# A change to a kernel

A Trainium2 kernel in Tile. Each change is traced through the code before it is run; then its result is given, and at the end why.

## The inputs

From the reference program:

~~~python
kernel_name = 'mk_gnn_preln_d1_gnn_r8_e6f850'
def setup_inputs(seed: int=0):
    np.random.seed(seed)
    _w = jnp.asarray
    def _rec_inputs():
        import jax
        import jax.numpy as jnp
        _gk = jax.random.key(seed)
        x = -0.000202 + 1 * jax.random.normal(jax.random.fold_in(_gk, 1), (12500, 128), jnp.float32)
        _s = jax.random.randint(jax.random.fold_in(_gk, 2), (200000,), 0, 12500, jnp.int32)
        _d = jax.random.randint(jax.random.fold_in(_gk, 3), (200000,), 0, 12500, jnp.int32)
        _loop = jnp.arange(12500, dtype=jnp.int32)
        src = jnp.concatenate([_s, _d, _loop])
        dst = jnp.concatenate([_d, _s, _loop])
        _o = jnp.argsort(dst, stable=True)
        src = src[_o]
        dst = dst[_o]
        edge_attr_20 = -8.62073e-06 + 0.999901 * jax.random.normal(jax.random.fold_in(_gk, 12), (412500, 20), jnp.float32)
        edge_weight = jax.random.uniform(jax.random.fold_in(_gk, 13), (412500,), jnp.float32, 0.0, 0.999999)
        return (x, src, dst, edge_attr_20, edge_weight)
    x, src, dst, edge_attr_20, edge_weight = _rec_inputs()
    def _L0_gnn_setup():
        import jax, jax.numpy as jnp
        import numpy as np
        N_ATOMS = 6250
        N_EDGES = 200000
        N_ATOM_BASIS = 128
        N_RBF = 20
        N_FILTERS = 128
        LOG2 = 0.6931471805599453
        def ssp(x):
            return jax.nn.softplus(x) - LOG2
        key = jax.random.key(seed)
        ks = jax.random.split(key, 16)
        x = jax.random.normal(ks[0], (N_ATOMS, N_ATOM_BASIS), dtype=jnp.float32)
        f_ij = jax.random.normal(ks[1], (N_EDGES, N_RBF), dtype=jnp.float32)
        rcut_ij = jax.random.uniform(ks[2], (N_EDGES,), dtype=jnp.float32)
        idx_i = jnp.sort(jax.random.randint(ks[3], (N_EDGES,), 0, N_ATOMS))
        idx_j = jax.random.randint(ks[4], (N_EDGES,), 0, N_ATOMS)
        s = lambda fi: 1.0 / np.sqrt(fi)
        W_in2f = jax.random.normal(ks[5], (N_ATOM_BASIS, N_FILTERS), dtype=jnp.float32) * s(N_ATOM_BASIS)
        W_f1 = jax.random.normal(ks[6], (N_RBF, N_FILTERS), dtype=jnp.float32) * s(N_RBF)
        b_f1 = jnp.zeros((N_FILTERS,), dtype=jnp.float32)
        W_f2 = jax.random.normal(ks[7], (N_FILTERS, N_FILTERS), dtype=jnp.float32) * s(N_FILTERS)
        b_f2 = jnp.zeros((N_FILTERS,), dtype=jnp.float32)
        W_o1 = jax.random.normal(ks[8], (N_FILTERS, N_ATOM_BASIS), dtype=jnp.float32) * s(N_FILTERS)
        b_o1 = jnp.zeros((N_ATOM_BASIS,), dtype=jnp.float32)
        W_o2 = jax.random.normal(ks[9], (N_ATOM_BASIS, N_ATOM_BASIS), dtype=jnp.float32) * s(N_ATOM_BASIS)
        b_o2 = jnp.zeros((N_ATOM_BASIS,), dtype=jnp.float32)
        return {'x': x, 'f_ij': f_ij, 'rcut_ij': rcut_ij, 'idx_i': idx_i, 'idx_j': idx_j, 'W_in2f': W_in2f, 'W_f1': W_f1, 'b_f1': b_f1, 'W_f2': W_f2, 'b_f2': b_f2, 'W_o1': W_o1, 'b_o1': b_o1, 'W_o2': W_o2, 'b_o2': b_o2}
    _L0_gnn_all = _L0_gnn_setup()
    _L0_gnn_in = {k: v for k, v in _L0_gnn_all.items() if k in ('W_in2f', 'W_f1', 'b_f1', 'W_f2', 'b_f2', 'W_o1', 'b_o1', 'W_o2', 'b_o2')}
    del _L0_gnn_all
    return {'x': x, 'src': src, 'dst': dst, 'edge_attr_20': edge_attr_20, 'edge_weight': edge_weight, 'L0_gnn_W_in2f': _L0_gnn_in['W_in2f'], 'L0_gnn_W_f1': _L0_gnn_in['W_f1'], 'L0_gnn_b_f1': _L0_gnn_in['b_f1'], 'L0_gnn_W_f2': _L0_gnn_in['W_f2'], 'L0_gnn_b_f2': _L0_gnn_in['b_f2'], 'L0_gnn_W_o1': _L0_gnn_in['W_o1'], 'L0_gnn_b_o1': _L0_gnn_in['b_o1'], 'L0_gnn_W_o2': _L0_gnn_in['W_o2'], 'L0_gnn_b_o2': _L0_gnn_in['b_o2']}
~~~

## The kernel

This version passes the check below. Parts that the changes do not touch are left out, as marked.

~~~python
from contextlib import ExitStack
import concourse.bass as bass
import concourse.tile as tile
from concourse import mybir
from concourse.ap import dram_disjoint_views
from concourse.masks import make_identity
from concourse._compat import with_exitstack
F32 = mybir.dt.float32
BF16 = mybir.dt.bfloat16
F16 = mybir.dt.float16
I32 = mybir.dt.int32
AF = mybir.ActivationFunctionType
ALU = mybir.AluOpType
PSUM = bass.MemoryType.PSUM
P = 128
TG = 16
CH = 512
NCHUNK = TG * P // CH
QT = CH // P
SEGS = (88, 44, 30, 14, 14, 8, 4)
XK = 300
RW = P + 1
VIEWS = 16
BG = 8
ZR = 8
ZN = 1
WR = 32
BACK = 8
UT = 6
BIG = float(1 << 11)
EPS = 1e-5
FIRST = 64
NEAR = 2 * P
def ceil_div(a, b):
    return -(-a // b)
# ... lines 36 to 56 left out
):
    nc = tc.nc
    N, D = x.shape
    NG, _, RBF, _ = f_t.shape
    NT = NG * TG
    assert D == P and src_t.shape == (P, NT)
    NTILE = ceil_div(N, P)
    SUMT = ceil_div(N + P, P)
    parts = next(n for n in range(3, SUMT + 1) if SUMT % n == 0)
    const = ctx.enter_context(tc.tile_pool(name="const", bufs=1))
    NBLK = NTILE
    NFLAG = 6 * len(SEGS) + 9
    QB = QT * NBLK
    assert sum(SEGS) == NG
    NCH = ceil_div(n_edges, CH)
    class Segment:
        def __init__(self, k):
            self.g0 = sum(SEGS[:k])
            self.c0 = self.g0 * NCHUNK
            self.c1 = min((self.g0 + SEGS[k]) * NCHUNK, NCH)
            own = [c * CH * N // n_edges for c in (self.c0, self.c1)]
            self.b0 = max(0, own[0] - P // 2) // (P * BG) * BG
            self.b1 = min(NBLK, ceil_div(own[1] + P // 2, P * BG) * BG)
            mean = ((self.c1 - self.c0) * CH - (own[1] - own[0])) / QT * P / N
            self.T = int(ceil_div(2 * (2 * mean + 4 * (2 * mean) ** 0.5), P))
            def low(m):
                return max(0, int(m - 5 * m ** 0.5)) // ZR * ZR
            self.low = low(mean)
            self.low_last = low(mean * (N % P or P) / P)
            self.rows = self.row(NBLK)
            self.table = tc.dram_tile([self.rows, RW], F32, name=f"slots{k}")
            self.views = dram_disjoint_views(self.table[:, :], VIEWS + 1)
            self.clears = []
            self.cleared = self.c0 + (self.c1 - self.c0) // 2 if k == 0 else self.c0
        def tiles(self, b):
            return self.T + (self.b0 <= b < self.b1)
        def row(self, b):
            return (b * self.T + min(max(b - self.b0, 0), self.b1 - self.b0)) * P
    def sbuf(name, shape, dtype=F32):
        return const.tile(shape, dtype, name=name)
    def spread(t, n):
        return t[:, None, :].to_broadcast([t.shape[0], n, P])
    QN = QT * P
    NQ = ceil_div(N, QN)
    NC = NG * NCHUNK
    NPART = ceil_div(NC, P)
    WP = 3 * WR
# ... lines 104 to 118 left out
    before = sbuf("before", [P, P])
# ... lines 120 to 123 left out
    after = sbuf("after", [P, P], F16)
# ... lines 125 to 136 left out
    ln = ctx.enter_context(tc.tile_pool(name="ln", bufs=2))
    state = ctx.enter_context(tc.tile_pool(name="state", bufs=1))
    early_room = state.tile([P, NTILE * P], F32, name="early_room", tag="agg")
# ... lines 140 to 146 left out
    def early_row(k):
        return early_room[0:1, rows_at + k * NC:rows_at + (k + 1) * NC]
    first = early_row(0).bitcast(I32)
    base, last_w, strays, kept_in = (early_row(k) for k in range(1, 5))
    def load_x(q):
        n = min(QT, NTILE - q * QT)
        full = min(n, N // P - q * QT)
        xb = ln.tile([P, QT, P], F32, name="xb")
        if full < n:
            nc.vector.memset(xb[:, full:n, :], 0.0)
            nc.sync.dma_start(xb[:N % P, full, :], x[q * QN + full * P:N, :])
        if full:
            nc.sync.dma_start(xb[:, :full, :], x[q * QN:q * QN + full * P, :]
                              .rearrange("(c p) f -> p c f", p=P))
        return xb
    def first_load(i):
        h = heads[i]
        nc.sync.dma_start(first[:, h], dst_c[h, 0:1].rearrange("c o -> o c"))
    def bounds(i, engine):
        h = heads[i]
        c0 = h.start
        while c0 < h.stop:
            t = table_of[c0]
            c1 = next((c for c in range(c0, h.stop) if table_of[c] != t), h.stop)
            engine.memset(base[:, c0:c1], float(tables[t][0]))
            engine.memset(last_w[:, c0:c1], float(tables[t][1] - WR))
            c0 = c1
            yield
    def shift(i):
        h = heads[i]
        nc.vector.tensor_sub(strays[:, h], first[:, h], base[:, h])
        nc.vector.tensor_scalar(kept_in[:, h], strays[:, h], 0.0, None, op0=ALU.max)
        nc.vector.tensor_tensor(kept_in[:, h], kept_in[:, h], last_w[:, h], op=ALU.min)
        nc.vector.tensor_copy(shifts[i], kept_in[:, h])
        nc.vector.tensor_tensor(strays[:, h], strays[:, h], kept_in[:, h], op=ALU.not_equal)
        nc.vector.tensor_reduce(bad[:, NFLAG - 1 - i:NFLAG - i], strays[:, h],
                                axis=mybir.AxisListType.X, op=ALU.max)
    def part_load(k):
        c0, n = parts_c[k]
        nc.sync.dma_start(dc[k][:n, :], dst_c[c0:c0 + n, :])
    def relative(k):
        n = parts_c[k][1]
        d0 = ln.tile([P, 1], F32, name="d0")
        nc.vector.tensor_copy(d0[:n, :], dc[k][:n, 0:1])
        nc.vector.tensor_scalar(rel[:n, k, :], dc[k][:n, :], d0[:n, :], None, op0=ALU.subtract)
    def rel_store(k):
        c0, n = parts_c[k]
        nc.sync.dma_start(rel_d[c0:c0 + n, :], rel[:n, k, :])
    def ranges(psum):
        ends = ln.tile([P, 2, NPART], F32, name="ends", bufs=1)
# ... lines 197 to 205 left out
        worst = ln.tile([P, 1], F32, name="worst_rel", bufs=1)
        nc.vector.tensor_reduce(worst, ends, axis=mybir.AxisListType.XY, op=ALU.max)
        nbad = psum.tile([P, QT, P], F32, name="nbad", tag="acc")[:1, 0, :1]
        nc.tensor.matmul(nbad, worst, ones, start=True, stop=True)
        nc.vector.tensor_copy(bad[:, NFLAG - 3:NFLAG - 2], nbad)
    def constants():
# ... lines 212 to 222 left out
        for _ in bounds(0, nc.gpsimd):
# ... lines 224 to 243 left out
        for t in range(QT):
            nc.vector.memset(turn[:, :, t:t + 1], -1.0 if t % 2 else 1.0)
        nc.vector.tensor_scalar(prow_i, prow_i, 7, None, op0=ALU.logical_shift_right)
        nc.vector.tensor_copy(prow, prow_i)
        nc.vector.scalar_tensor_tensor(after, ident, BIG, after, op0=ALU.mult, op1=ALU.add)
        nc.vector.tensor_scalar(rest_of, after, -1.0, 1.0, op0=ALU.mult, op1=ALU.add)
    def biases(psum):
        nc.vector.tensor_scalar(nbf1, bf1, -1.0, None, op0=ALU.mult)
        b12 = psum.tile([P, QT, P], F32, name="b12", tag="acc")[:, 0, :]
        nc.tensor.matmul(b12, bf1.to_broadcast([P, P]), wf2, start=True, stop=True)
        nc.vector.tensor_add(bf12, b12, bf2)
    def late_loads():
        nc.sync.dma_start(wo1, w_o1)
        nc.sync.dma_start(wo2, w_o2)
        nc.sync.dma_start(bo1, b_o1[:, None])
        nc.sync.dma_start(bo2, b_o2[None, :].to_broadcast([P, P]))
    def late_biases(psum):
        nc.vector.tensor_scalar(nbo1, bo1, -1.0, None, op0=ALU.mult)
        b12 = psum.tile([P, QT, P], F32, name="b12_out", tag="acc")[:, 0, :]
        nc.tensor.matmul(b12, bo1.to_broadcast([P, P]), wo2, start=True, stop=True)
        nc.vector.tensor_add(bo2, b12, bo2)
    early = {}
    quads = []
    def make_h(q, psum):
        n = min(QT, NTILE - q * QT)
        xb = early.pop(q, None)
        if xb is None:
            xb = load_x(q)
            for _ in range(3):
                yield
        st = ln.tile([P, QT, 6], F32, name="st")
        mv = ln.tile([P, QT, 2], F32, name="mv")
        for i in range(n):
            nc.vector.bn_stats(st[:, i, :], xb[:, i, :])
            nc.vector.bn_aggr(mv[:, i, :], st[:, i, :])
        rs = ln.tile([P, QT], F32, name="rs")
        nc.scalar.activation(rs[:, :n], mv[:, :n, 1], AF.Ln, bias=eps)
        nc.scalar.activation(rs[:, :n], rs[:, :n], AF.Exp, scale=-0.5)
        yield
        ve = ln.tile([P, QT], F32, name="ve")
        nc.vector.tensor_scalar(ve[:, :n], mv[:, :n, 1], EPS, -0.5, op0=ALU.add, op1=ALU.mult)
        r2 = ln.tile([P, QT], F32, name="r2")
# ... lines 286 to 289 left out
        for i in range(n):
            nc.vector.tensor_scalar(xb[:, i, :], xb[:, i, :], mv[:, i, 0:1], rs[:, i:i + 1],
                                    op0=ALU.subtract, op1=ALU.mult)
        yield
        xps = psum.tile([P, QT, P], F32, name="xps", tag="acc")
        for i in range(n):
            nc.tensor.transpose(xps[:, i, :], xb[:, i, :], ident)
        xT = ln.tile([P, QT, P], F32, name="xT")
        nc.scalar.activation(xT[:, :n, :], xps[:, :n, :], AF.Relu)
        yield
        hps = psum.tile([P, QT, P], F32, name="hps", tag="acc")
        for i in range(n):
            nc.tensor.matmul(hps[:, i, :], xT[:, i, :], win, start=True, stop=True)
        hb = ln.tile([P, QT, 3, P], BF16, name="hb")
        nc.scalar.activation(hb[:, :n, 0, :], hps[:, :n, :], AF.Copy)
        yield
        nc.vector.tensor_sub(hps[:, :n, :], hps[:, :n, :], hb[:, :n, 0, :])
        nc.scalar.activation(hb[:, :n, 1, :], hps[:, :n, :], AF.Copy)
        yield
        nc.vector.tensor_sub(hb[:, :n, 2, :], hps[:, :n, :], hb[:, :n, 1, :])
        for (b, rows), table in zip(tables, h3_t):
            lo = max(0, b - q * QN) // P
            hi = min(n, (b + rows - q * QN) // P)
            if lo < hi:
                r = q * QN + lo * P - b
# ... lines 315 to 317 left out
                if b + rows == QN:
                    yield
            if q == NQ - 1:
                for r in range(NTILE * P - b, rows, P):
                    if r >= 0:
                        nc.sync.dma_start(table[r:r + P, :], none)
        nc.sync.dma_start(
            h3[q * QN:q * QN + n * P, :].rearrange("(c p) f -> p c f", p=P),
            hb[:, :n, :, :].rearrange("p c k f -> p c (k f)"))
        yield
    def softplus_parts(a, r, z, bias):
        nc.scalar.activation(a, z, AF.Abs, bias=bias)
        nc.scalar.activation(r, z, AF.Relu, bias=bias)
    def softplus_end(a, r):
        softplus_logs(a)
        nc.vector.tensor_add(r, r, a)
    def softplus_logs(a):
        nc.scalar.activation(a, a, AF.Exp, scale=-1.0)
        nc.scalar.activation(a, a, AF.Ln, bias=half, scale=0.5)
    def x_pieces(t0, n):
        n0 = t0 * P
        full = min(n, N // P - t0)
        rest = N - n0 - full * P if full < n else 0
        pieces = []
        if full:
            pieces.append((P, slice(0, full), slice(n0, n0 + full * P)))
        if rest:
            pieces.append((rest, slice(full, n), slice(n0 + full * P, N)))
        return pieces
    def x_load(xo, pieces):
        for p, cs, rows in pieces:
            nc.sync.dma_start(xo[:p, cs, :], x[rows, :].rearrange("(c p) f -> p c f", p=p))
    def x_bias(xo, pieces, engine=nc.vector, b=bo2):
        for p, cs, rows in pieces:
            xi = xo[:p, cs, :]
            engine.tensor_add(xi, xi, spread(b[:p, :], xi.shape[1]))
    def finish(t0, n, sT, quad, psum, z, xo=None, bank=("v", 3)):
        pieces = x_pieces(t0, n)
        if xo is None:
            xo = quad.tile([P, QT, P], F32, name="xo", bufs=6)
# ... lines 358 to 361 left out
        a_n = quad.tile([P, 2, CH], F32, name="a_out", tag="a", bufs=2)[:, 0, :n * P]
        r_n = quad.tile([P, 2, CH], F32, name="r_out", tag="r", bufs=3)[:, 0, :n * P]
        nc.scalar.activation(a_n, z, AF.Abs, bias=bo1)
        softplus_logs(a_n)
        yield
        nc.vector.scalar_tensor_tensor(r_n, z, nbo1, a_n, op0=ALU.max, op1=ALU.add)
        yield
        v = psum.tile([P, QT, P], F32, name="v_out", tag=bank[0], bufs=bank[1])
        for i in range(n):
            nc.tensor.matmul(v[:, i, :], r_n[:, i * P:(i + 1) * P], wo2, start=True, stop=True)
        yield
        for p, cs, rows in pieces:
            xi = xo[:p, cs, :]
            nc.vector.tensor_add(xi, xi, v[:p, cs, :])
        yield
        for p, cs, rows in pieces:
            nc.sync.dma_start(out[rows, :].rearrange("(c p) f -> p c f", p=p), xo[:p, cs, :])
    def anyway(edge, quad, psum):
        none = edge.tile([P, SUMT // parts * P], F32, name="none", bufs=1)
# ... lines 381 to 384 left out
        with tc.For_i(0, NG, 1) as g:
            f = edge.tile([P, CH], F32, name="f")
# ... lines 387 to 390 left out
            for name, t in (("src", src_t), ("dst", dst_t)):
                e = edge.tile([P, TG], I32, name=name)
                nc.sync.dma_start(e, t[:, bass.ds(g * TG, TG)])
                ends.append(e)
            rcut = edge.tile([P, TG], F32, name="rcut")
            nc.sync.dma_start(rcut, rcut_t[:, bass.ds(g * TG, TG)])
            src = edge.tile([P, TG], F32, name="src_f")
            nc.vector.tensor_copy(src, ends[0])
            a = edge.tile([P, NCHUNK, CH], F32, name="a")
            r = edge.tile([P, NCHUNK, CH], F32, name="r")
            for c in range(NCHUNK):
                z = psum.tile([P, 2, CH], F32, name="z")[:, 0, :]
# ... lines 403 to 406 left out
            count = edge.tile([P, TG], F32, name="count")
            other = edge.tile([P, TG], F32, name="other")
            row = edge.tile([P, TG], I32, name="row")
            for t in range(TG):
                c, i = divmod(t, QT)
                nodes = psum.tile([P, P], F32, name="nodes")
                nc.tensor.transpose(nodes, src[:, t:t + 1].to_broadcast([P, P]), ident)
                same = quad.tile([P, P], F32, name="same")
                nc.vector.tensor_scalar(same, nodes, src[:, t:t + 1], rcut[:, t:t + 1],
                                        op0=ALU.is_equal, op1=ALU.mult)
                mark = quad.tile([P, P], F32, name="mark")
# ... lines 418 to 426 left out
                near = quad.tile([P, 3, P], BF16, name="near")
# ... lines 428 to 430 left out
                v = psum.tile([P, P], F32, name="v", bufs=3)
                nc.tensor.matmul(v, r[:, c, i * P:(i + 1) * P], wf2, start=True, stop=True)
                hg = quad.tile([P, P], F32, name="hg")
                nc.vector.tensor_add(hg, near[:, 1, :], near[:, 2, :])
                nc.vector.tensor_add(hg, hg, near[:, 0, :])
                m = quad.tile([P, P], F32, name="m")
                nc.vector.tensor_add(m, v, bf2)
                nc.vector.tensor_mul(m, m, hg)
                acc = psum.tile([P, P], F32, name="acc")
                nc.tensor.matmul(acc, same, m, start=True, stop=True)
                o = quad.tile([P, P], F32, name="o")
# ... lines 442 to 445 left out
        for t0 in range(0, NTILE, QT):
            n = min(QT, NTILE - t0)
            o = quad.tile([P, QT, P], F32, name="s_out")
            nc.sync.dma_start(o[:, :n, :], sums[t0 * P:(t0 + n) * P, :].rearrange("(c p) f -> p c f", p=P))
            tps = psum.tile([P, QT, P], F32, name="t_out", tag="nodes")
            for i in range(n):
                nc.tensor.transpose(tps[:, i, :], o[:, i, :], ident)
            sT = quad.tile([P, QT, P], F32, name="sT")
            nc.scalar.activation(sT[:, :n, :], tps[:, :n, :], AF.Copy)
            z = psum.tile([P, 2, CH], F32, name="z_out", tag="z")[:, 0, :]
            for _ in finish(t0, n, sT[:, :n, :].rearrange("p c f -> p (c f)"), quad, psum, z):
                pass
    with tc.tile_pool(name="edge", bufs=2) as edge, tc.tile_pool(
        name="quad", bufs=3
    ) as quad, tc.tile_pool(name="psum", bufs=1, space=PSUM) as psum, tc.tile_pool(name="state_ps", bufs=1, space=PSUM) as state_ps:
        NB = 2
        SB = 8
        kept = {}
        free = state_ps.tile([P, CH], F32, name="free")[:, :QB]
        free_v = free.rearrange("p (t b) -> p t b", b=NBLK)
        numbers = state_ps.tile([P, CH], F32, name="numbers")
        count_ps, bo2_ps = numbers[:, :P], numbers[:, P:2 * P]
        def clear(seg):
            todo = []
            def put(b, e, low):
                half = seg.tiles(b) * P // 2
                v = seg.views[VIEWS][seg.row(b):seg.row(e), :].rearrange(
                    "(r c) f -> r (c f)", c=half)
                for q in range(0, 2 * (e - b), P):
                    n = min(P, 2 * (e - b) - q)
                    for r in range(low, half - low, ZN * ZR):
                        w = min(ZN * ZR, half - low - r)
                        todo.append((
                            v[q:q + n, r * RW:(r + w) * RW].rearrange("r (k f) -> r k f", f=ZR * RW),
                            zero[:n, None, :].to_broadcast([n, w // ZR, ZR * RW])))
            full = (NBLK - 1) // BG * BG
            for b, e in ((0, seg.b0), (seg.b0, min(seg.b1, full)), (seg.b1, full)):
                if b < e:
                    put(b, e, seg.low)
            for b in range(full, NBLK):
                low = seg.low if b < NBLK - 1 else seg.low_last
                half = seg.tiles(b) * P // 2
                n = (half - 2 * low) // ZR
                for r in range(2):
                    r0 = seg.row(b) + r * half + low
                    todo.append((seg.views[VIEWS][r0:r0 + n * ZR, :]
                                 .rearrange("(q c) f -> q (c f)", c=ZR), zero[:n, :]))
            return todo
        puts = []
        def behind(inst, k, i):
            if k - BACK >= 0:
                tc.add_manual_dep(inst.ins, puts[(k - BACK) * QT + i],
                                  mybir.DependencyInfo(mybir.DependencyClass.Sync,
                                                       mybir.DependencyReason.DATA),
                                  reason="pace of the scatters")
        class Group:
            def __init__(self, g):
# ... lines 503 to 505 left out
                if g % NB == 0:
                    f = edge.tile([P, NB, CH], F32, name="f")
# ... lines 508 to 513 left out
                if i % SB == 0:
                    w = min(SB, ceil_div(self.seg.c1, NCHUNK) - g) * TG
                    cols = slice(g * TG, g * TG + w)
                    src_i = edge.tile([P, SB * TG], I32, name="src_i")
                    nc.sync.dma_start(src_i[:, :w], src_t[:, cols])
                    rcut = edge.tile([P, SB * TG], F32, name="rcut")
# ... lines 520 to 525 left out
                self.rel = edge.tile([WP, NCHUNK, CH], BF16, name="rel", bufs=4)
                nc.sync.dma_start(self.rel, rel_d[g * NCHUNK:(g + 1) * NCHUNK, :][None, :, :]
                                  .to_broadcast([WP, NCHUNK, CH]))
                self.inb = {}
                self.pair = {}
                self.near = {}
            def rows(self, c):
                k = self.g * NCHUNK + c
                t = table_of[k]
                i = int(k >= FIRST)
                at = k - heads[i].start
                self.near[c] = edge.tile([WP, P], BF16, name="near", bufs=8)
                start = nc.sync.value_load(shifts[i][0:1, at:at + 1], min_val=0,
                                           max_val=tables[t][1] - WR)
                nc.sync.dma_start(self.near[c], h3_t[t][bass.ds(start, WR), :]
                                  .rearrange("r (k f) -> (r k) f", f=P))
            def columns(self):
                self.edges()
                self.starts()
            def edges(self):
                if len(self.cols) == 3:
                    w, src_i, _ = self.cols
                    part = edge.tile([P, SB * TG], I32, name="part")
                    nc.vector.tensor_scalar(part[:, :w], src_i[:, :w], 7, None,
                                            op0=ALU.logical_shift_right)
                    blk = edge.tile([P, SB * TG], F32, name="blk")
                    nc.vector.tensor_copy(blk[:, :w], part[:, :w])
                    nc.vector.tensor_scalar(src_i[:, :w], src_i[:, :w], P - 1, None,
                                            op0=ALU.bitwise_and)
                    place = edge.tile([P, SB * TG], F32, name="place")
# ... lines 556 to 558 left out
            def starts(self):
                if len(self.cols) == 5:
                    w, blk = self.cols[0], self.cols[3]
                    seg = self.seg
                    row = edge.tile([P, 2, SB * TG], F32, name="row_of")
                    for i in range(2):
                        r = row[:, i, :w]
                        nc.vector.tensor_scalar(r, blk[:, :w], float(i - seg.b0), 0.0,
                                                op0=ALU.add, op1=ALU.max)
                        nc.vector.tensor_scalar(r, r, float(seg.b1 - seg.b0), float(P),
                                                op0=ALU.min, op1=ALU.mult)
                        nc.vector.scalar_tensor_tensor(r, blk[:, :w], float(seg.T * P), r,
                                                       op0=ALU.mult, op1=ALU.add)
                    row_t = row[:, :, :w].rearrange("p i (c t) -> p i c t", t=QT)
                    start = edge.tile([P, SB * TG], F32, name="start")
# ... lines 574 to 584 left out
            def hidden(self, c):
                z = psum.tile([P, 2, CH], F32, name="z")
                for k in range(2):
                    rows = slice(32 * (c + k), 32 * (c + k) + RBF)
                    mm = nc.tensor.matmul(z[:, k, :], wf1[rows, :], self.f[rows, :],
                                          start=True, stop=True)
                    if k == 0:
                        behind(mm, self.g * NCHUNK + c - LZ, 3)
                self.pair[c] = z
            def hidden_log(self, c):
                z = self.pair[c]
                a = quad.tile([P, 2, CH], F32, name="a", bufs=2)
                nc.scalar.activation(a, z, AF.Abs, bias=bf1)
                nc.scalar.activation(a, a, AF.Exp, scale=-1.0)
                self.pair[c] = z, a
                nc.scalar.activation(a, a, AF.Ln, bias=half, scale=0.5)
            def half_log(self, k):
                if k == 0:
                    self.half = self.pair[0], quad.tile([P, 2, CH], F32, name="a", bufs=2)
                z, a = (t[:, k, :] for t in self.half)
                nc.scalar.activation(a, z, AF.Abs, bias=bf1)
                softplus_logs(a)
            def half_end(self, k):
                if k == 0:
                    self.pair[0] = quad.tile([P, 2, CH], F32, name="r")
                z, a = (t[:, k, :] for t in self.half)
                nc.vector.scalar_tensor_tensor(self.pair[0][:, k, :], z, nbf1, a,
                                               op0=ALU.max, op1=ALU.add)
            def hidden_end(self, c):
                z, a = self.pair[c]
                r = quad.tile([P, 2, CH], F32, name="r")
                nc.vector.scalar_tensor_tensor(r, z, nbf1, a, op0=ALU.max, op1=ALU.add)
                self.pair[c] = r
            def blocks(self, c):
                inb = quad.tile([P, QT, NBLK], F16, name="inb")
                nc.vector.tensor_tensor(
                    inb, count_ps[:, None, :NBLK].to_broadcast([P, QT, NBLK]),
                    self.blk[:, c * QT:(c + 1) * QT, None].to_broadcast([P, QT, NBLK]),
                    op=ALU.is_equal)
                self.inb[c] = inb.rearrange("p t b -> p (t b)")
            def rank(self, c):
                seg = self.seg
                if c == 0:
                    self.top = edge.tile([P, TG], F32, name="top")
                    self.slot = edge.tile([P, TG], I32, name="slot", bufs=4)
                k = self.g * NCHUNK + c
                if k > seg.c0:
                    self.pass_on()
                if k == seg.cleared and k > seg.c0:
                    used = self.used()
                    self.limit(6 * len(segs), ALU.is_gt, seg.low, used[:, :, :NBLK - 1])
# ... lines 636 to 639 left out
            def rank_end(self, c):
                nc.vector.tensor_reduce(self.top[:, c * QT:(c + 1) * QT], free_v,
                                        axis=mybir.AxisListType.X, op=ALU.max)
                seg = self.seg
                if self.g * NCHUNK + c == seg.c1 - 1:
# ... lines 645 to 653 left out
                        if b0 < b1:
                            self.limit(i + 1, ALU.is_gt, seg.tiles(b0) * P // 2,
                                       both[:, :, 0, b0:b1])
                if c == self.n - 1 or self.g == 0:
                    w = slice(c * QT if self.g == 0 else 0, (c + 1) * QT)
                    top = self.top[:, w]
                    nc.vector.scalar_tensor_tensor(top, top, -BIG,
                                                   turn.rearrange("p c t -> p (c t)")[:, w],
                                                   op0=ALU.add, op1=ALU.mult)
                    nc.vector.tensor_add(top, top, self.start[:, w])
                    nc.vector.tensor_scalar(self.slot[:, w], top, 0.0, float(seg.rows - 1),
                                            op0=ALU.max, op1=ALU.min)
            def pass_on(self):
                nc.tensor.matmul(free, rest_of, kept["inb"], start=False, stop=False,
                                 skip_group_check=True)
            def used(self):
                used = state.tile([1, QT, NBLK], F32, name="used")
                nc.vector.tensor_copy(used.rearrange("p t b -> p (t b)"), free[0:1, :])
                return used
            def limit(self, k, op, bound, used):
                ext = state.tile([1, 1], F32, name="ext")
                nc.vector.tensor_reduce(ext, used, axis=mybir.AxisListType.XY,
                                        op=ALU.max if op == ALU.is_gt else ALU.min)
                nc.vector.tensor_scalar(bad[:, k:k + 1], ext, float(bound), None, op0=op)
            def window(self, c):
                at = quad.tile([WP, CH], BF16, name="at")
                nc.vector.tensor_scalar(at, self.rel[:, c, :], prow[:WP, :], None,
                                        op0=ALU.is_equal)
                self.at_w = at
            def bias(self, c):
                v = psum.tile([P, QT, P], F32, name="v", bufs=3)
                nc.scalar.activation(v, spread(bf12, QT), AF.Copy)
                return v
            def value(self, c, v):
                r = self.pair[c // 2 * 2][:, c % 2, :]
                k = self.g * NCHUNK + c - 1
                for i in range(QT):
                    mm = nc.tensor.matmul(v[:, i, :], r[:, i * P:(i + 1) * P], wf2,
                                          start=False, stop=True, skip_group_check=True)
                    if i == 0:
                        behind(mm, k, k % 2)
                return v
            def pick(self, c, at, ps):
                near = self.near.pop(c)
                k = self.g * NCHUNK + c - 2
                for i in range(QT):
                    mm = nc.tensor.matmul(ps[:, i, :], at[:, i * P:(i + 1) * P], near,
                                          start=i == 0, stop=i == QT - 1, skip_group_check=True)
                    if i == 0:
                        behind(mm, k, 2 + k % 2)
            def picked(self, c, ps):
                hg = quad.tile([P, QT, P], F32, name="hg", bufs=2)
                for i in range(QT):
                    j = c * QT + i
                    nc.scalar.activation(hg[:, i, :], ps[:, i, :], AF.Copy,
                                         scale=self.rcut[:, j:j + 1])
                return hg
            def message(self, c, v, hg):
                o = quad.tile([P, QT, RW], F32, name="o", bufs=8)
                nc.vector.tensor_copy(o[:, :, P], self.place[:, c * QT:(c + 1) * QT])
                nc.vector.tensor_mul(o[:, :, :P], v, hg)
                views = self.seg.views
                for i in range(QT):
                    j = c * QT + i
                    put = nc.gpsimd.indirect_dma_start(
                        out=views[j % VIEWS],
                        out_offset=bass.IndirectOffsetOnAxis(ap=self.slot[:, j:j + 1], axis=0),
                        in_=o[:, i, :],
                        in_offset=None,
                    )
                    puts.append(put.ins.name)
                    if i == 0 and self.g * NCHUNK + c == self.seg.cleared:
                        for name in self.seg.clears:
                            tc.add_manual_dep(
                                put.ins, name,
                                mybir.DependencyInfo(mybir.DependencyClass.Sync,
                                                     mybir.DependencyReason.DATA),
                                reason="cleared slots")
        class Collect:
            def __init__(self, seg):
# ... lines 734 to 736 left out
                while b < NBLK:
                    T = seg.tiles(b)
# ... lines 739 to 745 left out
            def load(self, u):
                if u >= len(self.units):
                    return
                b, nb, t0, nt = self.units[u]
                T, r = self.seg.tiles(b), self.seg.row(b)
                m = edge.tile([P, UT, RW], F32, name="m", bufs=6)
                nc.sync.dma_start(
                    m[:, :nb * nt, :].rearrange("p (b t) f -> p b (t f)", b=nb),
                    self.seg.table[r:r + nb * T * P, :]
                    .rearrange("(b p t) f -> p b t f", p=P, t=T)[:, :, t0:t0 + nt, :]
                    .rearrange("p b t f -> p b (t f)"))
                self.m[u] = m
            def compare(self, u, engine=nc.vector):
                _, nb, _, nt = self.units[u]
                n = nb * nt
                to = edge.tile([P, UT, P], F32, name="to", bufs=3)
                m = self.m[u]
                if engine is nc.vector:
                    nc.vector.tensor_tensor(to[:, :n, :],
                                            count_ps[:, None, :].to_broadcast([P, n, P]),
                                            m[:, :n, P:].to_broadcast([P, n, P]),
                                            op=ALU.is_equal)
                else:
                    for j in range(n):
                        engine.tensor_scalar(to[:, j, :], places, m[:, j, P:], None,
                                             op0=ALU.is_equal)
                self.to[u] = to
            def add(self, u):
                b0, nb, t0, nt = self.units[u]
                m, to = self.m.pop(u), self.to.pop(u)
                for j in range(nb * nt):
                    b, t = b0 + j // nt, t0 + j % nt
                    i = b % QT
                    if i == 0 and t == 0:
                        banks = BANKS if "rest" in kept else BANKS[:1]
                        tag, bufs = banks[b // QT % len(banks)]
                        self.acc[b // QT] = psum.tile([P, QT, P], F32, name="acc", tag=tag,
# ... lines 783 to 788 left out
            def ends(self, u):
                b0, nb, t0, nt = self.units[u]
                b = b0 + nb - 1
                return t0 + nt == self.seg.tiles(b) and (b % QT == QT - 1 or b == NBLK - 1)
            def keep(self):
                for b in self.done:
                    b0 = b // QT * QT
                    acc = self.acc.pop(b // QT)
                    if "agg" not in kept:
                        kept["agg"] = state.tile([P, NBLK, P], F32, name="agg")
                    sums_b = kept["agg"][:, b0:b + 1, :]
                    if self.seg is segs[0]:
                        nc.scalar.activation(sums_b, acc[:, :b + 1 - b0, :], AF.Copy)
                    else:
                        nc.vector.tensor_add(sums_b, sums_b, acc[:, :b + 1 - b0, :])
                self.done = []
        BANKS = [("acc", 1), ("v", 3)]
        groups = {}
        NEXT = table_of.index(1) - 1
        LG, LW, LR, LZ = 12, 6, 6, 4
        DELAY, BEYOND = 7, 8
        HEAD = (0, 2, 4)
        def of(k):
            return groups[k // NCHUNK], k % NCHUNK
        hgs, ats, vs, bs = {}, {}, {}, {}
        summed = []
        owed = []
        made = {}
        def part(name, upto, make):
            for j in range(made.get(name, -1) + 1, min(upto, NCH - 1) + 1):
                make(*of(j))
                made[name] = j
        def pairs(make):
            return lambda g, c: None if c % 2 else make(g, c)
        def rows(g, c):
            g.rows(c)
        def blocks(g, c):
            if c == 0:
                g.columns()
            g.blocks(c)
        def hidden(g, c):
            g.hidden(c)
        def hidden_log(g, c):
            g.hidden_log(c)
        def hidden_end(g, c):
            g.hidden_end(c)
        def window(g, c):
            g.window(c)
            ats[g.g * NCHUNK + c] = g.at_w
        def group(j):
            if j not in groups and j < NG:
                groups[j] = Group(j)
        def ranks(j):
            if 0 <= j < NCH:
                g, c = of(j)
                g.rank(c)
                yield
                g.rank_end(c)
        tops, ps = [], {}
        def step(k, units=()):
            def has(j):
                return 0 <= j < NCH
            for j in range(max(groups) + 1, min(k + LG, 2 * k + 8) // NCHUNK + 1):
                group(j)
            part("rows", min(k + LW, 2 * k + 5, NEXT if k < NEXT - 3 else NCH), rows)
            for c, u in units:
                c.load(u + AHEAD)
            def message(k):
                g, c = of(k)
                g.message(c, vs.pop(k), hgs.pop(k))
            if k in vs:
                message(k)
            if not k:
                next(h[1])
            for r in tops:
                for _ in r:
                    pass
            tops.clear()
            def keep():
                for c in owed:
                    c.keep()
                owed.clear()
            if k < NCH or not units:
                keep()
            if has(k + 1):
                g, c = of(k + 1)
                hgs[k + 1] = g.picked(c, ps.pop(k + 1))
                if k + 1 not in vs:
                    vs[k + 1] = g.value(c, bs.pop(k + 1))
            if k in HEAD:
                part("log", k + LZ - 1, pairs(hidden_log))
            if has(k + 2):
                g, c = of(k + 2)
                if k + 2 not in ps:
                    ps[k + 2] = psum.tile([P, QT, P], F32, name="picked", tag="v", bufs=3)
                g.pick(c, ats.pop(k + 2), ps[k + 2])
                if k + 2 > 0:
                    bs[k + 2] = g.bias(c)
            part("window", k + 3, window)
            if k not in HEAD:
                part("end", min(k + LZ - 2, made.get("log", -1)), pairs(hidden_end))
            part("blocks", min(k + LR + 1, 2 * k + 3), blocks)
            for c, u in units:
                c.compare(u)
                keep()
            if 0 <= k < HEAD[-1]:
                message(k + 1)
            upto = max(made["rank"], min(k + LR, 2 * k + 3))
            ready = [ranks(j) for j in range(made["rank"] + 1, upto + 1)]
            made["rank"] = upto
            for r in ready[:-1]:
                for _ in r:
                    pass
            for r in ready[-1:]:
                next(r, None)
                tops.append(r)
            if k in HEAD:
                part("end", made["log"] - 1, pairs(hidden_end))
            elif k != -1:
                part("log", min(k + LZ - 1, made["hidden"]), pairs(hidden_log))
            if k not in HEAD[:-1]:
                part("hidden", k + LZ, pairs(hidden))
            for c, u in units:
                if summed:
# ... lines 913 to 917 left out
        AHEAD = 3
        clears = [(seg, d) for seg in segs for d in clear(seg)]
        due = [seg.cleared - 20 if seg is segs[0] else seg.c0 - 10 for seg in segs]
        todo = [sum(seg is s for s, _ in clears) for seg in segs]
        t0, i = 8, 0
        while i < len(segs):
            j = max(range(i, len(segs)), key=lambda j: sum(todo[i:j + 1]) / (due[j] - t0))
            n = sum(todo[i:j + 1])
            for m in range(n):
                zeros.setdefault(t0 + m * (due[j] - t0) // n, []).append(clears.pop(0))
            t0, i = due[j], j + 1
        at = [seg.c1 + DELAY for seg in segs[:-1]]
        work = [sum(seg.tiles(b) for b in range(NBLK)) for seg in segs[:-1]]
        end = NCH + BEYOND
        rate = {}
        while len(rate) < len(at):
            n = len(at) - len(rate)
            j = max(range(n), key=lambda j: sum(work[j:n]) / (end - at[j]))
            for i in range(j, n):
                rate[i] = sum(work[j:n]) / (end - at[j])
            end = at[j]
        pos = 0.0
        todo = []
        for i, c in enumerate(collects[:-1]):
            for u, (_, nb, _, nt) in enumerate(c.units):
                pos = max(pos, at[i])
                todo.append((int(pos), c, u))
                pos += nb * nt / rate[i]
        i, k = 0, todo[0][0]
        units[k] = [todo[0][1:]]
        while i < len(todo):
            k += 1
            while i < len(todo) and todo[i][0] < k:
                if i + 1 < len(todo):
                    units.setdefault(k, []).append(todo[i + 1][1:])
                else:
                    units.setdefault(k, [])
                i += 1
                if todo[i - 1][1].ends(todo[i - 1][2]):
                    break
        def x_ahead(homes, engine, b):
            pending = []
            for q, xo in homes:
                n = min(QT, NTILE - q * QT)
                pieces = x_pieces(q * QT, n)
                x_load(xo, pieces)
                xs[q] = xo
                pending.append((xo, pieces))
                yield
                yield
                if len(pending) > 2:
                    x_bias(*pending.pop(0), engine, b)
            for w in pending:
                yield
                x_bias(*w, engine, b)
        def as_quad(t):
            return t.rearrange("p (c f) -> p c f", f=P)
        xs = {}
        NX = 16
        def early_homes():
            for q in range(NX):
                if q < 8:
                    yield q, quad.tile([P, QT, P], F32, name="xo", bufs=8)
                elif q < 14:
                    yield q, ln.tile([P, QT, P], F32, name="xo", tag=("xb", "xT", "left")[q // 2 - 4],
                                     bufs=2)
                else:
                    t = ln.tile([P, QT, 3, P], BF16, name="xo", tag="hb", bufs=2)
                    yield q, as_quad(t.rearrange("p c k f -> p (c k f)")[:, :2 * CH].bitcast(F32))
        def late_homes():
            t = None
            for q in range(NX, NQ):
                i = (q - NX) % 2
                if i == 0:
                    if q < NX + 8:
                        t = edge.tile([P, NCHUNK, CH], BF16, name="xr", tag="rel", bufs=4)
                        t = t.rearrange("p c e -> p (c e)").bitcast(F32)
                    else:
                        t = edge.tile([P, NB, CH], F32, name="xf", tag="f")
                        t = t.rearrange("p b e -> p (b e)")
                yield q, as_quad(t[:, i * CH:(i + 1) * CH])
# ... lines 999 to 1016 left out
        def side():
            others = rest()
            for i in range(1000):
                if i % 9 == 0 and 2 + i // 9 < NQ:
                    quads.append(make_h(2 + i // 9, psum))
                for m in list(quads):
                    if next(m, 1):
                        quads.remove(m)
                if i >= 5 and next(others, 1) and not quads and 2 + i // 9 >= NQ:
                    return
                yield
        with tc.manual_schedule():
# ... lines 1029 to 1089 left out
            worst = state.tile([1, 1], F32, name="worst")
# ... lines 1091 to 1097 left out
            z = psum.tile([P, 2, CH], F32, name="z_out", tag="z")
# ... lines 1099 to 1103 left out
            def stages(q):
                for d in (1, 2, 3, 4, 5):
                    if 0 <= q - d < NQ:
                        next(outs[q - d], None)
# ... lines 1108 to 1130 left out
    with tc.If(missed > 0):
        with tc.tile_pool(name="any_e", bufs=2) as edge, tc.tile_pool(
            name="any_q", bufs=2
        ) as quad, tc.tile_pool(name="any_ps", bufs=1, space=PSUM) as psum:
            anyway(edge, quad, psum)
_WEIGHTS = ["W_in2f", "W_f1", "b_f1", "W_f2", "b_f2", "W_o1", "b_o1", "W_o2", "b_o2"]
def kernel(**inputs):
# ... lines 1138 to 1145 left out
    def padded(a, spread=0):
        more = np.arange(pad, dtype=a.dtype) * spread % x.shape[0]
        return np.concatenate([np.asarray(a), more.astype(a.dtype)])
    def by_partition(a):
        return np.ascontiguousarray(a.reshape(-1, P).T)
# ... lines 1151 to 1164 left out
    args = [
        nc.dram_tensor(f"in_{k}", a.shape, mybir.dt.from_np(a.dtype), kind="ExternalInput").ap()
        for k, a in arrays.items()
    ]
    args.append(nc.dram_tensor("out_0", x.shape, F32, kind="ExternalOutput").ap())
# ... lines 1170 to 1174 left out
~~~

## The check

Each version is built for the chip and then run in the instruction-level simulator with its race detector on. The run must end, and the outputs must be finite and agree with the reference within bounds. A version can fail by a data race, a semaphore race, a deadlock, NaN or inf, wrong values, a read of memory that it has not written, or a refusal by the build. The simulator fills memory that was never written with NaN and refuses most reads of bytes that still belong to an earlier tile. Tile gives a tile its slot at its first write; tiles of one tag take their slots in the order in which the code first writes them, while other ready work may be reordered; a deadlock over slots is found when the kernel is built.

## Change 1, to the kernel above

~~~diff
--- before.py
+++ after.py
@@ -17,7 +17,7 @@
 CH = 512
 NCHUNK = TG * P // CH
 QT = CH // P
-SEGS = (88, 44, 30, 14, 14, 8, 4)
+SEGS = (86, 44, 26, 14, 14, 8, 3, 3, 4)
 XK = 300
 RW = P + 1
 VIEWS = 16
@@ -276,6 +276,8 @@
         for i in range(n):
             nc.vector.bn_stats(st[:, i, :], xb[:, i, :])
             nc.vector.bn_aggr(mv[:, i, :], st[:, i, :])
+        if q == 1:
+            yield
         rs = ln.tile([P, QT], F32, name="rs")
         nc.scalar.activation(rs[:, :n], mv[:, :n, 1], AF.Ln, bias=eps)
         nc.scalar.activation(rs[:, :n], rs[:, :n], AF.Exp, scale=-0.5)
@@ -294,16 +296,22 @@
         xps = psum.tile([P, QT, P], F32, name="xps", tag="acc")
         for i in range(n):
             nc.tensor.transpose(xps[:, i, :], xb[:, i, :], ident)
+        if q == 1:
+            yield
         xT = ln.tile([P, QT, P], F32, name="xT")
         nc.scalar.activation(xT[:, :n, :], xps[:, :n, :], AF.Relu)
         yield
         hps = psum.tile([P, QT, P], F32, name="hps", tag="acc")
         for i in range(n):
             nc.tensor.matmul(hps[:, i, :], xT[:, i, :], win, start=True, stop=True)
+        if q == 1:
+            yield
         hb = ln.tile([P, QT, 3, P], BF16, name="hb")
         nc.scalar.activation(hb[:, :n, 0, :], hps[:, :n, :], AF.Copy)
         yield
         nc.vector.tensor_sub(hps[:, :n, :], hps[:, :n, :], hb[:, :n, 0, :])
+        if q == 1:
+            yield
         nc.scalar.activation(hb[:, :n, 1, :], hps[:, :n, :], AF.Copy)
         yield
         nc.vector.tensor_sub(hb[:, :n, 2, :], hps[:, :n, :], hb[:, :n, 1, :])
@@ -591,12 +599,16 @@
                     if k == 0:
                         behind(mm, self.g * NCHUNK + c - LZ, 3)
                 self.pair[c] = z
-            def hidden_log(self, c):
+            def hidden_abs(self, c):
                 z = self.pair[c]
                 a = quad.tile([P, 2, CH], F32, name="a", bufs=2)
                 nc.scalar.activation(a, z, AF.Abs, bias=bf1)
+                self.pair[c] = z, a
+            def hidden_log(self, c):
+                if not isinstance(self.pair[c], tuple):
+                    self.hidden_abs(c)
+                _, a = self.pair[c]
                 nc.scalar.activation(a, a, AF.Exp, scale=-1.0)
-                self.pair[c] = z, a
                 nc.scalar.activation(a, a, AF.Ln, bias=half, scale=0.5)
             def half_log(self, k):
                 if k == 0:
@@ -654,8 +666,8 @@
                         if b0 < b1:
                             self.limit(i + 1, ALU.is_gt, seg.tiles(b0) * P // 2,
                                        both[:, :, 0, b0:b1])
-                if c == self.n - 1 or self.g == 0:
-                    w = slice(c * QT if self.g == 0 else 0, (c + 1) * QT)
+                if c == self.n - 1 or self.g < 2:
+                    w = slice(c * QT if self.g < 2 else 0, (c + 1) * QT)
                     top = self.top[:, w]
                     nc.vector.scalar_tensor_tensor(top, top, -BIG,
                                                    turn.rearrange("p c t -> p (c t)")[:, w],
@@ -870,6 +882,8 @@
                 owed.clear()
             if k < NCH or not units:
                 keep()
+            if not k:
+                groups[0].hidden_abs(2)
             if has(k + 1):
                 g, c = of(k + 1)
                 hgs[k + 1] = g.picked(c, ps.pop(k + 1))
@@ -877,6 +891,8 @@
                     vs[k + 1] = g.value(c, bs.pop(k + 1))
             if k in HEAD:
                 part("log", k + LZ - 1, pairs(hidden_log))
+            if k + 1 in HEAD:
+                part("hidden", k + LZ, pairs(hidden))
             if has(k + 2):
                 g, c = of(k + 2)
                 if k + 2 not in ps:
@@ -884,6 +900,8 @@
                 g.pick(c, ats.pop(k + 2), ps[k + 2])
                 if k + 2 > 0:
                     bs[k + 2] = g.bias(c)
+                if k - 1 in HEAD:
+                    vs[k + 2] = g.value(c, bs.pop(k + 2))
             part("window", k + 3, window)
             if k not in HEAD:
                 part("end", min(k + LZ - 2, made.get("log", -1)), pairs(hidden_end))
@@ -891,9 +909,13 @@
             for c, u in units:
                 c.compare(u)
                 keep()
-            if 0 <= k < HEAD[-1]:
+            if 0 <= k <= HEAD[-1] + 1:
                 message(k + 1)
-            upto = max(made["rank"], min(k + LR, 2 * k + 3))
+            if k in HEAD:
+                part("end", made["log"] - 1, pairs(hidden_end))
+            if 1 <= k <= HEAD[-1]:
+                next(h[1], None)
+            upto = max(made["rank"], min(k + LR, 2 * k + 3 - (k >= 0)))
             ready = [ranks(j) for j in range(made["rank"] + 1, upto + 1)]
             made["rank"] = upto
             for r in ready[:-1]:
@@ -902,9 +924,7 @@
             for r in ready[-1:]:
                 next(r, None)
                 tops.append(r)
-            if k in HEAD:
-                part("end", made["log"] - 1, pairs(hidden_end))
-            elif k != -1:
+            if k not in HEAD and k != -1:
                 part("log", min(k + LZ - 1, made["hidden"]), pairs(hidden_log))
             if k not in HEAD[:-1]:
                 part("hidden", k + LZ, pairs(hidden))
~~~

### Trace

1. The hunks, in order.
- `SEGS` goes from 7 to 9 entries. This moves `c0`, `c1`, `T`, `low`, the slot tables, `NFLAG`, and the clear and collect timing.
- `make_h` gets four extra yields for q == 1 (tiles `xb`, `xps`, `hps`, `hb`; PSUM tag "acc").
- `hidden_log` splits into `hidden_abs` plus the rest (tags "z", "a").
- `rank_end` writes `slot` per chunk for groups 0 and 1.
- `step` changes: an early `hidden_abs(2)`, `hidden` earlier at k = -1, 1, 3, `value(k+2)` at k = 1, 3, 5, `message(k+1)` through k = 5, "end" earlier, `h[1]` advanced at k = 1..4, and ranks one fewer in the head.

2. Sizes of `SEGS`. The sum is 86+44+26+14+14+8+3+3+4 = 202, and the old sum is 88+44+30+14+14+8+4 = 202, so `assert sum(SEGS) == NG` holds. The group starts are 0, 86, 130, 156, 170, 184, 192, 195, 198. `NFLAG` goes from 51 to 63. The shape of `bad` is left out; the printed uses index it by `NFLAG` and `6 * len(segs)`.

3. Do three-group segments give legal tables? Segment 6 has c0 = 768 and c1 = 780, that is 6144 edges of which about 186 are own. Its mean is 5958/4·128/12500 = 15.3 and T = ceil(2(30.5+22.1)/128) = 1. `low` = int(15.3-19.5) is negative, so 0. The own nodes run from 11915 to 12101, so b0 = 88 and b1 = 96. Segment 7 has b0 = 88 and b1 = 98. With `full` = 96, `clear` puts (0,88) and (88,96), and an empty (98,96) is skipped. `half` is 64 or 128, divisible by ZR = 8, so the rearranges are whole. Capacity 64 against 30.5 with deviation 5.5 leaves room, and an overflow raises a flag that leads to `anyway`. Segment 2 gets T = 6 and segment 0 keeps T = 16. These close.

4. Are clears issued before the scatters that depend on them? `due` becomes 152, 334, 510, 614, 670, 726, 758, 770, 782, strictly rising from t0 = 8, so no division by zero arises. Each clear is placed before `due`, at least 10 steps before the `message` of `cleared`. The manual dependence names an issued instruction.

5. Column tiles with `bufs=2` when segments last 12 chunks. Segment 8's `rcut` is made when (k+12)//4 reaches 198, at k = 780. It takes the slot of segment 6, whose last reader is `picked(779)` at step 778. `place` of segment 6 is last read by `message(779)` at step 779, and segment 8's `place` is made at step 785. All readers come earlier in code order, so no cycle arises. The `f` tile is keyed on `g % NB`, and segment 7 starts at odd group 195. How an odd group takes `f` is in left-out lines of `__init__`; the printed condition is by g, not by segment.

6. Collect timing. `at` for segments 5, 6, 7 is 775, 787, 799, and `end` is 814. The differences stay positive. The placing loop breaks after one quad per step, so about 25 steps per segment are needed and the work runs past 814. The old last entry started at 799 and also ran past it, to about 824. Now three collects queue up. Whether the first `AHEAD` loads of several waiting collects could fill tag "m" (6 slots) depends on lines of `step` and the main loop that are left out. This stays open.

7. Softplus in the head. Suspicion: is `pair[2]` still z at step 0? The old step 0 ran `part("log", 3)`, which handles chunk 2 from z, and step -1 skips log, so the printed order supports a `hidden(2)` at step -2 and no earlier log. `hidden_abs(2)` stores `(z, a)`, and `hidden_log` then sees a tuple and unpacks a. Other pairs take the non-tuple branch, calling abs first. `hidden_end` still finds a pair.

8. "z" has one slot. The new `hidden` call at k = -1 covers only chunk 3, an odd one that `pairs` skips; hidden(2) comes at step -2, by `k + LZ`. It needs z of pair 0 released by `half_end`. `part("end", min(0, ...))` in the same step would call `hidden_end(0)` on a finished r tile if "end" were not already recorded, so the pair-0 work appears done by then; the calls themselves are left out. hidden(4) at step 1 follows end(2) at step 0. hidden(6) at step 3 follows end(4) at step 2. hidden(8) at step 4 follows end(6) in that step, because log(6) ran at the end of step 3. These orders hold.

9. `value` operands. Step 1 issues value(2) and value(3); `r` of pair 2 was written in step 0. Step 3 issues 4 and 5 from pair 4, ended in step 2. Step 5 issues 6 and 7 from pair 6, ended in step 4. `bs` of each chunk is made in the same call, just before the new `value`, and the next step's `if k + 1 not in vs` skips it. The new `value` adds onto the bias written by ScalarE with `start=False`. The Trainium skill's PSUM page says such a write leaves the written-bits alone and a matmul without the first flag adds only where they are set. The bits come from the preceding TensorE use of that "v" slot: `pick` sets `start=True` on i = 0 only and then covers all four column ranges of the bank, so all bits end set, and `value` itself never clears any. The change swaps no tile or flag here.

10. Slots of tag "v" (3). At step 1, message(2) comes after ps3 and v3 are made, so v2, ps3, v3 are live: three. At step 5: v6, ps7, v7. At step 6: v7, ps8, v8. It never reaches four.

11. Message order and slots. Messages run 0 and 1 at step 0, then 2 through 6 at steps 1 to 5, none at step 6, 7 at step 7. `puts` stays in chunk order, so `behind` indexes the right scatter. Rank limits are 1, 2, 4, 6, 8, 10, 11 for k = -1..5, and the deferred `rank_end` is flushed before the message of the next step. message(2) at step 1 needs rank 2: limit 2 at step 0, flushed in `tops`. message(4) at step 3 reads group 1's slot before rank 7 exists, and the `self.g < 2` branch writes it per chunk. Group 2's slot comes with rank 11, flushed at step 6, before message(8). Closed.

12. `make_h(1)`. It has six stops when x is preloaded, now ten, and four more `next` calls at k = 1..4 match the four added yields. `hps` of tag "acc" (one slot) is then live across steps. A quad 2 generator started in `side` at step 6 without preload reaches its transposes on its sixth call, step 11, after `h[1]` ends. The calls before step 0 are left out. Table 1's rows are read only once k nears `NEXT`, after these stores.

13. Weighing. No printed line shows a failure. The open points are slot cycles over "acc", "z" and "m" through unseen calls. The riskiest access is `message(4)` reading `slot` at step 3, closed by `if c == self.n - 1 or self.g < 2`. The forecast is a pass, with a build-time deadlock as the main alternative.

Verdict before the run: it passes the check (chance of passing: 76 in 100).

### Result

The version passed the check.

## Why change 1 passed

A near version read memory that it had not written, or went out of bounds:

~~~text
RuntimeError: Attempt to read data for sbuf tensor slot_584 (id: 95) accessed memory that's uninitialized
~~~

From that version to this one:

~~~diff
--- before.py
+++ after.py
@@ -667,6 +667,6 @@
                             self.limit(i + 1, ALU.is_gt, seg.tiles(b0) * P // 2,
                                        both[:, :, 0, b0:b1])
-                if c == self.n - 1 or self.g == 0:
-                    w = slice(c * QT if self.g == 0 else 0, (c + 1) * QT)
+                if c == self.n - 1 or self.g < 2:
+                    w = slice(c * QT if self.g < 2 else 0, (c + 1) * QT)
                     top = self.top[:, w]
                     nc.vector.scalar_tensor_tensor(top, top, -BIG,
~~~

The easiest place to break is the read of group 1's slot numbers in `self.slot[:, j:j + 1]`. `message(4)` is written in step 3, before that step's ranks. The new limit `2 * k + 3 - (k >= 0)` gives 6 at k = 2, so only ranks up to 6 have ended by then; chunk 7, group 1's last, is ranked later in step 3.

The line that keeps it right is `if c == self.n - 1 or self.g < 2`, with the matching `w`. The `rank_end` of chunk 4 then writes its own four columns before the scatter reads them.

The near version kept `self.g == 0`. There group 1's whole `slot` is written only at c = 3 (chunk 7), after the code of `message(4)`. Its simulator refused a read of `slot_584` as "uninitialized". The message gives no reader; likely it is this first scatter of group 1.

The kernel before the change had the same `self.g == 0`. Its limit `2 * k + 3` gave 7 at k = 2, and `tops` was flushed at the start of step 3, so rank 7 ended before `message(4)`.

The deciding rule is that the slot columns be written earlier in code order than the read; it comes from the code and the message.

On a chip. No chip run of this version is shown, and a pass in the simulator leaves that open.

The trace in hindsight. The forecast was right. Step 11 decided it: it recounted the limits 1, 2, 4, 6, 8, 10, 11, saw that `message(4)` comes before rank 7, and named the `self.g < 2` branch as the writer. The pass settles, for the simulator and the build, the doubts left open in steps 6 and 8 about slot cycles over "m" and "z", and the one over "acc" in step 12. Those steps rested on left-out lines: the lines of the main loop that start the collects' first loads (`Collect.load` itself is printed), the calls before step 0, and the start of `side`. Step 5 also left the odd-group `f` tile to unseen lines of `__init__`.

To carry over. When a change lowers how far ahead a producer runs, or moves its consumer earlier, recount by step which pieces are written before each read, especially where one write per group covers several chunks.
